# A change to a kernel

A Trainium2 kernel in raw Bass. Each change is traced through the code before it is run; then its result is given, and at the end why.

## The inputs

The reference program's inputs, by name, type and shape:

~~~text
L0_attn_x: float32 [4, 1024, 128]
L0_attn_Wq: float32 [128, 128]
L0_attn_bq: float32 [128]
L0_attn_Wk: float32 [128, 128]
L0_attn_bk: float32 [128]
L0_attn_Wv: float32 [128, 128]
L0_attn_bv: float32 [128]
L0_attn_Wo: float32 [128, 128]
L0_attn_bo: float32 [128]
L0_attn_rel_emb: float32 [32, 16]
L0_ffn_q_node_w: float32 [15, 128]
L0_ffn_q_node_b: float32 [15]
L0_ffn_q_w1: float32 [16, 128, 64]
L0_ffn_q_b1: float32 [16, 64]
L0_ffn_q_w2: float32 [16, 64, 128]
L0_ffn_q_b2: float32 [16, 128]
L0_ffn_k_node_w: float32 [15, 128]
L0_ffn_k_node_b: float32 [15]
L0_ffn_k_w1: float32 [16, 128, 64]
L0_ffn_k_b1: float32 [16, 64]
L0_ffn_k_w2: float32 [16, 64, 128]
L0_ffn_k_b2: float32 [16, 128]
L0_ffn_v_node_w: float32 [15, 128]
L0_ffn_v_node_b: float32 [15]
L0_ffn_v_w1: float32 [16, 128, 64]
L0_ffn_v_b1: float32 [16, 64]
L0_ffn_v_w2: float32 [16, 64, 128]
L0_ffn_v_b2: float32 [16, 128]
L1_attn_Wq: float32 [128, 128]
L1_attn_Wk: float32 [128, 128]
L1_attn_Wv: float32 [128, 128]
L1_ffn_W_r: float32 [128, 128]
L1_ffn_W_k: float32 [128, 128]
L1_ffn_W_v: float32 [128, 128]
L1_ffn_mu_r: float32 [128]
L1_ffn_mu_k: float32 [128]
~~~

## The kernel

This version passes the check below. Parts that the changes do not touch are left out, as marked.

~~~python
from contextlib import ExitStack
import concourse.bass as bass
from concourse import mybir
ALU = mybir.AluOpType
ACT = mybir.ActivationFunctionType
AXX = mybir.AxisListType.X
F32, F32R = mybir.dt.float32, mybir.dt.float32r
BF16 = mybir.dt.bfloat16
P = 128
B = 4
T = 1024
D = 128
HEADS = 16
HD = D // HEADS
NT = B * T // P
TPB = T // P
CH = 512
TPC = CH // P
# ... lines 19 to 21 left out
PARTS = 3
SROWS = PARTS * PARTS * HD
MROW = 96
HSZ = PARTS * HD * T
BUCKETS = 32
MAX_DIST = 128
NEAR = 2 * P
# ... lines 29 to 38 left out
VW = 32
class Mem:
    def __init__(self, nc, ctx, tag):
        self.nc, self.ctx, self.tag = nc, ctx, tag
    def sb(self, name, shape, dt=F32):
        return self.ctx.enter_context(self.nc.sbuf_tensor(f"{self.tag}_{name}", shape, dt))
    def ps(self, name, shape, dt=F32):
        return self.ctx.enter_context(self.nc.psum_tensor(f"{self.tag}_{name}", shape, dt))
    def sem(self, name):
        return self.nc.alloc_semaphore(name=f"{self.tag}_{name}")
class Steps:
    def __init__(self, eng, sem, base=0):
        self.eng, self.sem, self.base, self.n = eng, sem, base, 0
# ... lines 52 to 58 left out
def wait_alone(eng, sem, value, passed):
    eng.wait_ge(sem, value)
    eng.sem_inc(passed, 1)
def load_weights(nc, m, g, ins):
# ... lines 63 to 93 left out
    with nc.Block() as block:
        @block.sync
        def _(sp):
# ... lines 97 to 114 left out
        def _(act):
# ... lines 116 to 145 left out
        def _(pool):
# ... lines 147 to 173 left out
        def _(dve):
            dve.memset(b2f[:, :, :], 0.0).then_inc(zeroed, 1)
            st = Steps(dve, split)
            st.did(dve.memset(g["selT"][:, :], 0.0))
            dve.wait_ge(erow_ready, 1)
            dve.memset(erow[:, 0:P - 1], 0.0).then_inc(erow_ready, 1)
            dve.wait_ge(loaded_b2, 16 * FF)
            dve.wait_ge(zeroed, 1)
            for i in range(PARTS):
                src = b2f if i == 0 else b2d
                st.did(dve.tensor_copy(g["b2p"][:, i, :, :], src[:, :, :]))
                st.settle()
                if i < PARTS - 1:
                    st.did(dve.tensor_tensor(b2d[:, :, :], src[:, :, :], g["b2p"][:, i, :, :], ALU.subtract))
                    st.settle()
        @block.tensor
        def _(pe):
            pe.wait_ge(loaded_rel, 32)
            pe.matmul(psE[0:HEADS, 0:ERW], rel[:, :], onehot[:, :], start=True, stop=True).then_inc(bias_ready, 1)
            pe.wait_ge(made, 10)
            pe.wait_ge(loaded_w, 16 * W_N)
            for i in range(7):
                pe.transpose(psW[:, i, :], wnat[:, i, :], identf[:, :])
            pe.transpose(psN[:, 0:FF * NODES], nodes_nat[:, :], identf[0:FF * NODES, 0:FF * NODES]).then_inc(transposed, 1)
            pe.wait_ge(eb_loaded, 16)
            for i in range(HEADS // 2):
                if i >= 2:
                    pe.wait_ge(flip_taken, i - 1)
                pe.matmul(psF[i % 2][:, :], flip[:, :], ebrev[:, 2 * i:2 * i + 2, :].rearrange("p h q -> p (h q)"), start=True, stop=True).then_inc(flipped, 1)
def pipeline(eng, stages, count=NCH):
    most = max(lag for _, lag in stages)
    start = most + 2 + most % 2
    def step(n, u, static):
        for stage, lag in stages:
            if not static:
                stage(n - lag, (u - lag) % 2, False)
            elif 0 <= n - lag < count:
                stage(n - lag, (u - lag) % 2, n - lag < 2)
# ... lines 212 to 228 left out
        self.passed = m.sem("passed")
# ... lines 230 to 259 left out
def project_heads(nc, m, g, w, biased):
# ... lines 261 to 271 left out
    passed = m.sem("passed_split")
    stored = [m.sem(f"stored{u}") for u in range(2)]
    STORES = 2 * PARTS
    with nc.Block() as block:
        @block.vector
        def _(dve):
# ... lines 278 to 281 left out
            def values(c, u, early):
                dve.wait_ge(qkv_done, c + 1)
                v_all = g["v_all"][:, :, :, :].rearrange("p h (c t) e -> p h c t e", t=TPC)
                for t in range(TPC):
                    vout = v_all[:, :, c, t, :]
                    vin = psV[u][:, t, :].rearrange("p (h e) -> p h e", h=HEADS)
                    if biased:
                        last = dve.tensor_tensor(vout, vin, g["bv"][:, :].rearrange("p (h e) -> p h e", h=HEADS), ALU.add)
                    else:
                        last = dve.tensor_copy(vout, vin)
                last.then_inc(v_taken, 1)
# ... lines 293 to 297 left out
        def _(pool):
            def rests(c, u, early):
                wait_alone(pool, hi_ready, c + 1, passed)
                pool.tensor_tensor(rest[:, u], qk[:, u], parts[u][:, :, 0, :], ALU.subtract).then_inc(rest_ready, 1)
            pipeline(pool, [(rests, 3)])
        @block.scalar
        def _(act):
# ... lines 305 to 330 left out
        def _(pe):
# ... lines 332 to 350 left out
        def _(sp):
            def store(part, ready):
                def run(c, u, early):
                    sp.wait_ge(ready, c + 1)
                    at = (c - u) * (HSZ // 2) + u * CH
                    q = bass.AP(g["q_dram"].tensor, at + part * HD * T, [[B * HSZ, HEADS], [T, HD], [1, CH]])
                    sp.dma_start(q, parts[u][:, 0, part, :]).then_inc(stored[u], 16)
                    k = bass.AP(g["k_dram"].tensor, at + part * T, [[B * HSZ, HEADS], [PARTS * T, HD], [1, CH]])
                    sp.dma_start(k, parts[u][:, 1, part, :]).then_inc(stored[u], 16)
                return run
            pipeline(sp, [(store(0, hi_ready), 0), (store(1, mid_ready), 1), (store(2, lo_ready), 1)])
            for u in range(2):
                sp.wait_ge(stored[u], 16 * STORES * NCH // 2)
def attend_heads(nc, m, g, causal):
    SUMMED = TPB // 2
    ORDER = list(range(TPB)) if causal else [5, 4, 6, 3, 1, 0, 2, 7]
    def sums_before(k):
        return sum(qb < SUMMED for qb in ORDER[:k])
    NG = HEADS * B
    LAG = 3
    ROWS_AT = LAG
    halves = [[h for h in range(2) if (h + 1) * CH > kb * P] for kb in range(TPB)]
    first_unit = [sum(len(x) for x in halves[:kb]) for kb in range(TPB + 1)]
    UNITS = first_unit[-1]
    NS = 3
# ... lines 376 to 381 left out
    qS = [m.sb(f"qS{u}", [P, T], BF16) for u in range(B)]
    kS = [m.sb(f"kS{u}", [P, T], BF16) for u in range(B)]
    probs = [m.sb(f"probs{p}", [P, TPB, T]) for p in range(2)]
    masked = [m.sb(f"masked{p}", [P, TPB, P]) for p in range(2)] if not causal else None
    v_ones = [m.sb(f"v_ones{p}", [P, TPB, VW]) for p in range(2)]
    v_only = [m.sb(f"v_only{p}", [P, TPB, VW]) for p in range(2)] if not causal else None
    ones_only = m.sb("ones_only", [P, VW]) if not causal else None
    mx = m.sb("mx", [P, 2, TPB])
    NMP = 2 if causal else 3
    nm = m.sb("nm", [P, 2, NMP, TPB], BF16)
    mrow = [m.sb(f"mrow{p}", [NMP * TPB, P], BF16) for p in range(2)]
# ... lines 393 to 396 left out
    oT = [m.sb(f"oT{p}", [P, 2 * P]) for p in range(2)]
    psM = [m.ps(f"psM{i}", [P, T]) for i in range(2)]
    psS = [m.ps(f"psS{i}", [P, CH]) for i in range(NS)]
    psO = m.ps("psO", [P, CH])
    psR = psO[0:NMP * TPB, 2 * P:3 * P]
    cleared, pool_ready = m.sem("cleared"), m.sem("pool_ready")
    s_loaded = [m.sem(f"s_loaded{u}") for u in range(B)]
    r_loaded = [m.sem(f"r_loaded{u}") for u in range(B)]
    o_stored = [m.sem(f"o_stored{p}") for p in range(2)]
    maxima_done = m.sem("maxima_done")
    max_taken = m.sem("max_taken")
    nm_hi, nm_ready = m.sem("nm_hi"), m.sem("nm_ready")
    later_done, later_kept = m.sem("later_done"), m.sem("later_kept")
    nm_steps = m.sem("nm_steps")
    rows_done, rows_taken = m.sem("rows_done"), m.sem("rows_taken")
    scores_done = m.sem("scores_done")
    exp_done = m.sem("exp_done")
    near_done = m.sem("near_done")
    v_staged, passed = m.sem("v_staged"), m.sem("passed")
    pv_done, o_taken = m.sem("pv_done"), m.sem("o_taken")
    def program(eng, step):
        for u in range(B):
            step(u, u, u)
        with eng.Fori(1, HEADS - 1) as h:
            for u in range(B):
                step(h * B + u, u, None)
        for u in range(B):
            step(NG - B + u, u, NG - B + u)
    with nc.Block() as block:
        @block.sync
        def _(sp):
            def load_s(n, u):
                q = bass.AP(g["q_dram"].tensor, n * HSZ, [[T, PARTS * HD], [0, PARTS], [1, T]])
                sp.dma_start(qS[u][0:SROWS, :], q).then_inc(s_loaded[u], 16)
                k = bass.AP(g["k_dram"].tensor, n * HSZ, [[0, PARTS], [T, HD * PARTS], [1, T]])
                sp.dma_start(kS[u][0:SROWS, :], k).then_inc(s_loaded[u], 16)
            def load_r(n, u):
                sp.wait_ge(rows_taken, n + 1)
                sp.dma_start(qS[u][MROW:MROW + NMP, :].rearrange("s (q w) -> s q w", w=P), mrow[u % 2][:, :]).then_inc(r_loaded[u], 16)
# ... lines 436 to 440 left out
            def step(n, u, known):
                if known is None or known < NG - 3:
                    if known != 0:
                        sp.wait_ge(scores_done, n * UNITS)
                    load_s(n + 3, (u + 3) % B)
                if known is None or known < NG - 1:
                    load_r(n + 1, (u + 1) % B)
                if known != 0:
                    sp.wait_ge(o_taken, n)
                    sp.dma_start(store_at(n - 1), oT[(u + 1) % 2][:, :]).then_inc(o_stored[(u + 1) % 2], 16)
            def store_at(n):
                return bass.AP(g["o_dram"].tensor, n * (VW * T), [[2 * P, 4], [T, VW], [1, 2 * P]])
# ... lines 453 to 458 left out
        def _(dve):
            for u in range(B):
                dve.memset(qS[u][:, :].bitcast(F32), 0.0)
                dve.memset(kS[u][:, :], 1.0).then_inc(cleared, 1)
            def maxima(n, p, static):
                for k in range(TPB):
                    qb = ORDER[k]
                    dve.wait_ge(maxima_done, n * TPB + k + 1)
                    w = (qb + 1) * P if causal else T
                    if k == 0 and (static is None or static >= 2):
                        dve.wait_ge(nm_ready, n - 1)
                        if not causal:
                            dve.wait_ge(later_done, (n - 1) * SUMMED)
                    dve.tensor_reduce(mx[:, p, qb:qb + 1], psM[k % 2][:, 0:w], AXX, ALU.max, negate=not causal).then_inc(max_taken, 1)
                if not causal:
                    return
                dve.wait_ge(max_taken, (n + 1) * TPB)
                if static is None or static >= 2:
                    dve.wait_ge(rows_done, n - 1)
                dve.tensor_scalar(nm[:, p, 0, :], mx[:, p, :], -1.0, None, ALU.mult).then_inc(nm_hi, 1)
                dve.wait_ge(nm_hi, n + 1)
                dve.scalar_tensor_tensor(nm[:, p, 1, :], mx[:, p, :], -1.0, nm[:, p, 0, :], ALU.mult, ALU.subtract).then_inc(nm_ready, 1)
            for n in range(2):
                maxima(n, n, n)
            def step(n, u, known):
                if known is None or known < NG - 2:
                    maxima(n + 2, u % 2, None if known is None else known + 2)
            program(dve, step)
        @block.gpsimd
        def _(pool):
# ... lines 489 to 495 left out
            pool.memset(mrow[0][:, :], 0.0).then_inc(pool_ready, 1)
            pool.wait_ge(pool_ready, 1)
# ... lines 498 to 500 left out
            pool.memset(v_ones[1][:, :, HD:2 * HD], 1.0).then_inc(pool_ready, 1)
            def stage_v(n, p):
                src = g["v_all"][:, :, :, :].rearrange("p h (b t) e -> p (h b) t e", b=B)[:, n, :, :]
                ins = pool.tensor_copy(v_ones[p][:, :, 0:HD], src)
                if not causal:
                    ins = pool.tensor_copy(v_only[p][:, :, 0:HD], src)
                ins.then_inc(v_staged, 1)
            def minus_maxima(n, p, static):
                st = Steps(pool, nm_steps, n * 3)
                wait_alone(pool, max_taken, (n + 1) * TPB, passed)
                if static is None or static >= 2:
                    wait_alone(pool, rows_done, n - 1, passed)
# ... lines 513 to 518 left out
                pool.tensor_tensor(nm[:, p, 2, :], nm_rest[:, p, :], nm[:, p, 1, :], ALU.subtract).then_inc(nm_ready, 1)
# ... lines 520 to 522 left out
            pool.wait_ge(pool_ready, 2)
# ... lines 524 to 527 left out
            def step(n, u, known):
# ... lines 529 to 532 left out
                for kb in range(TPB):
                    a, z = near(kb)
                    wait_alone(pool, exp_done, n * UNITS + first_unit[kb + 1], passed)
                    if causal:
                        pool.tensor_tensor(probs[p][:, kb, a:z], probs[p][:, kb, a:z], ebias_of(n, u, z - a), ALU.mult).then_inc(near_done, 1)
                    else:
                        if kb == 0 and (known is None or known >= 2):
                            pool.wait_ge(pv_done, n - 1)
                        pool.tensor_tensor(masked[p][:, kb, 0:z - a], probs[p][:, kb, a:z], g["tri"][:, 0:z - a], ALU.mult).then_inc(near_done, 1)
                    if kb == 1 and not causal and more:
                        keep_later(n + 1, 1 - p)
                    if kb == LAG and more:
                        if known != 0:
                            pool.wait_ge(pv_done, n)
                        stage_v(n + 1, 1 - p)
            def ebias_of(n, u, w):
                return g["ebias"][:, n // B if isinstance(n, int) else (n - u) // B, 0:w]
            program(pool, step)
        @block.scalar
        def _(act):
            def take_rows(n, u, static):
                p = u % 2
                act.wait_ge(rows_done, n + 1)
                if static is None or static >= 2:
                    m2 = (u + 2) % B
                    act.wait_ge(r_loaded[m2], (n - 2 - m2 + B) * (16 // B))
                act.activation(mrow[p][:, :], psR, ACT.Copy).then_inc(rows_taken, 1)
            def sum_later(n, k, p, static):
# ... lines 561 to 564 left out
                act.wait_ge(max_taken, n * TPB + k + 1)
# ... lines 566 to 571 left out
            act.wait_ge(pool_ready, 1)
# ... lines 573 to 579 left out
            def take_o(n, p, static):
                act.wait_ge(pv_done, n + 1)
                if static is None or static >= 2:
                    act.wait_ge(o_stored[p], (n - p) * 8)
                act.activation(oT[p][:, :], psO[:, 0:2 * P], ACT.Copy).then_inc(o_taken, 1)
            def step(n, u, known):
                p = u % 2
                for kb in range(TPB):
                    for i, h in enumerate(halves[kb]):
                        a, z = columns(kb, h)
                        unit = first_unit[kb] + i
                        act.wait_ge(scores_done, n * UNITS + unit + 1)
                        if kb == 0 and i == 0 and (known is None or known >= 2):
                            act.wait_ge(pv_done, n - 1)
                        act.activation(probs[p][:, kb, a:z], psS[unit % NS][:, a - h * CH:z - h * CH], ACT.Exp).then_inc(exp_done, 1)
# ... lines 595 to 607 left out
        def _(pe):
            def max_scores(n, u, k, static):
                qb = ORDER[k]
                if static is None or static > 0 or k >= 2:
                    pe.wait_ge(max_taken, n * TPB + k - 1)
                    if not causal and ORDER[k - 2] < SUMMED:
                        pe.wait_ge(later_done, n * SUMMED + (sums_before(k - 1) if k >= 2 else sums_before(TPB + k - 1) - SUMMED))
                if k == 0:
                    pe.wait_ge(s_loaded[u], (n - u + B) * (32 // B))
# ... lines 617 to 623 left out
                last.then_inc(maxima_done, 1)
            def max_rows(n, p, static):
                pe.wait_ge(nm_ready, n + 1)
                if static is None or static > 0:
                    pe.wait_ge(o_taken, n - 1)
                pe.matmul(psR, nm[:, p, :, :].rearrange("p s q -> p (s q)"), g["identb"][:, :], start=True, stop=True).then_inc(rows_done, 1)
            def scores(n, u, kb, static):
                if kb == 0:
                    pe.wait_ge(r_loaded[u], (n - u + B) * (16 // B))
                for i, h in enumerate(halves[kb]):
                    a, z = columns(kb, h)
                    unit = first_unit[kb] + i
                    if static is None or static > 0 or unit >= NS:
                        pe.wait_ge(exp_done, n * UNITS + unit + 1 - NS)
                    masks = causal and i == 0
                    last = pe.matmul(psS[unit % NS][:, a - h * CH:z - h * CH], kS[u][:, kb * P:(kb + 1) * P], qS[u][:, a:z], start=True, stop=not masks)
                    if masks:
                        last = pe.matmul(psS[unit % NS][:, a - h * CH:a - h * CH + P], g["identb"][:, :], g["masknegT"][:, :], start=False, stop=True)
                    last.then_inc(scores_done, 1)
            def values(n, p, kb, static):
                if kb == 0:
                    pe.wait_ge(v_staged, n + 1)
                    pe.wait_ge(rows_taken, min(n + 2, NG) if isinstance(n, int) else n + 2)
                    if static is None or static > 0:
                        pe.wait_ge(o_taken, n)
                if causal:
                    pe.wait_ge(near_done, n * TPB + kb + 1)
                    for c in range(4):
                        out = psO[c * VW:(c + 1) * VW, 0:2 * P]
                        pr = probs[p][:, kb, :].rearrange("p (q w) -> p q w", w=P)
# ... lines 654 to 660 left out
                    if kb == TPB - 1:
                        last.then_inc(pv_done, 1)
                    return
                pe.wait_ge(exp_done, n * UNITS + first_unit[kb + 1])
                pr = probs[p][:, kb, :].rearrange("p (q w) -> p q w", w=P)
                for c in range(4):
                    out = psO[c * VW:(c + 1) * VW, 0:2 * P]
                    if kb == 0 and c == 0:
                        pe.matmul(out.rearrange("p (q w) -> p q w", w=P), ones_only[:, :], pr[:, 0:TPB:TPB - 1, :],
                                  start=True, stop=False, tile_position=(0, 0))
                        pe.matmul(out[:, P:2 * P], v_only[p][:, 0, :], pr[:, TPB - 1, :], start=False, stop=False, tile_position=(0, 0))
                    elif kb < c:
                        pe.matmul(out.rearrange("p (q w) -> p q w", w=P), v_ones[p][:, kb, :], pr[:, c:TPB - c:TPB - 1 - 2 * c, :],
                                  start=kb == 0, stop=False, tile_position=(0, c * VW))
                    elif kb >= TPB - 1 - c:
                        pe.matmul(out[:, P:2 * P], ones_only[:, :], pr[:, TPB - 1 - c, :], start=False, stop=False, tile_position=(0, c * VW))
                    else:
                        pe.matmul(out[:, P:2 * P], v_ones[p][:, kb, :], pr[:, TPB - 1 - c, :], start=False, stop=False, tile_position=(0, c * VW))
                    if 0 < c == kb:
                        pe.matmul(out[:, 0:P], ones_only[:, :], pr[:, c, :], start=False, stop=False, tile_position=(0, c * VW))
                if kb < TPB - 1:
                    return
                pe.wait_ge(near_done, (n + 1) * TPB)
                for half in range(2):
                    for c in range(4):
                        qb = TPB - 1 - c if half else c
                        last = pe.matmul(psO[c * VW:(c + 1) * VW, half * P:(half + 1) * P], v_only[p][:, qb, :], masked[p][:, qb, :],
                                         start=False, stop=half == 1, tile_position=(0, c * VW))
                last.then_inc(pv_done, 1)
            pe.wait_ge(cleared, 1)
            for n in range(2):
                for qb in range(TPB):
                    max_scores(n, n, qb, n)
                if n == 0:
                    max_rows(0, 0, 0)
            def step(n, u, known):
                p = u % 2
                for kb in range(TPB):
                    scores(n, u, kb, known)
                    if known is None or known < NG - 2:
                        max_scores(n + 2, (u + 2) % B, kb, None)
                    if kb == ROWS_AT and (known is None or known < NG - 1):
                        max_rows(n + 1, 1 - p, None if known is None or known else 0)
                    if kb == LAG + 1:
                        values(n, p, 0, known)
                    if kb > LAG:
                        values(n, p, kb - LAG, known)
                    if kb < LAG and known != 0:
                        values(n - 1, 1 - p, kb - LAG + TPB, None if known is None else known - 1)
# ... lines 710 to 715 stand in the diff
        self.den = m.sb("den", [P, B * T * HEADS // P])
        self.rden = m.sb("rden", [P, B * T * HEADS // P])
        self.num = [m.sb(f"num{i}", [P, T]) for i in range(2)]
        self.inv = [m.sb(f"inv{i}", [P, T]) for i in range(2)]
        self.den_loaded, self.rden_ready, self.rden_stored = m.sem("den_loaded"), m.sem("rden_ready"), m.sem("rden_stored")
        self.loaded = [m.sem(f"heads_loaded{i}") for i in range(B)]
        self.att_ready = m.sem("att_ready")
    def reciprocals(self, dve):
        dve.wait_ge(self.den_loaded, 16)
        dve.reciprocal(self.rden[:, :], self.den[:, :]).then_inc(self.rden_ready, 1)
    def divide(self, pool, c, u, att):
        b = c // CPB
        num, inv = (t[b % 2][:, :].rearrange("p (c q w) -> p c q w", q=2, w=P) for t in (self.num, self.inv))
        for k in range(TPC):
            at = k if u == 0 else TPC - 1 - k
            last = pool.tensor_tensor(att[:, u, k, :], num[:, at, u, :], inv[:, at, u, :], ALU.mult)
        last.then_inc(self.att_ready, 1)
    def load(self, sp):
        g, o, r = self.g, self.g["o_dram"].tensor, self.g["r_dram"].tensor
        half = T // 2
        sp.dma_start(self.den[:, :], bass.AP(o, HD * T, [[VW * T, HEADS * B], [half, 2], [1, half]])).then_inc(self.den_loaded, 16)
        for b in range(2):
            self.load_num(sp, b)
        sp.wait_ge(self.rden_ready, 1)
        sp.dma_start(bass.AP(r, 0, [[half, P], [1, half]]), self.rden[:, :]).then_inc(self.rden_stored, 16)
        sp.wait_ge(self.rden_stored, 16)
        for b in range(B):
# ... lines 743 to 745 left out
            sp.dma_start(self.inv[b % 2][:, :], bass.AP(r, b * T, [[B * T, HEADS], [0, HD], [1, T]])).then_inc(self.loaded[b], 16)
    def load_num(self, sp, b):
        o = self.g["o_dram"].tensor
        sp.dma_start(self.num[b % 2][:, :], bass.AP(o, b * (VW * T), [[B * VW * T, HEADS], [T, HD], [1, T]])).then_inc(self.loaded[b], 16)
def add_projected(nc, m, g):
# ... lines 751 to 766 left out
    route_steps, cleared, lows_done = m.sem("route_steps"), m.sem("cleared"), m.sem("lows_done")
    ROUTE = 3 + DEPTH
    with nc.Block() as block:
        @block.sync
        def _(sp):
            gather.load(sp)
        @block.gpsimd
        def _(pool):
# ... lines 775 to 784 left out
            def low_part(c):
                pool.wait_ge(xnT_ready, 2 * c + 2)
                pool.tensor_tensor(g["x_lo"][:, c * CH:(c + 1) * CH], xnT_now[:, c % 2, :], g["x_hi"][:, c * CH:(c + 1) * CH].bitcast(F32),
                                   ALU.subtract).then_inc(lows_done, 1)
# ... lines 789 to 800 left out
        def _(dve):
            dve.memset(sel[:, :, :, :], 0.0).then_inc(cleared, 1)
            gather.reciprocals(dve)
            def add(c, u, early):
# ... lines 805 to 808 left out
                wait_alone(dve, added, c + 1, norm.passed)
# ... lines 810 to 842 left out
        def _(act):
            def root(c, u, early):
                norm.take_root(act, c, u)
            def turned(c, u, early):
                act.wait_ge(transposed, c + 1)
                if not early:
                    act.wait_ge(noded, c - 1)
                    act.wait_ge(lows_done, c - 1)
                act.activation(xnT_now[:, u, :], psT[u][:, :], ACT.Copy).then_inc(xnT_ready, 1)
                act.activation(g["x_hi"][:, bass.ds(c * CH, CH)], psT[u][:, :], ACT.Copy).then_inc(xnT_ready, 1)
            def selected(c, u, early):
                act.wait_ge(sel_turned, c + 1)
                act.activation(g["selT"][:, bass.ds(c * CH, CH)], psL[:, :], ACT.Copy).then_inc(sel_taken, 1)
            pipeline(act, [(turned, 2), (root, 1), (selected, 4)])
        @block.tensor
        def _(pe):
# ... lines 859 to 887 left out
def trees(nc, m, g):
# ... lines 889 to 896 left out
    psO = [m.ps(f"psO{i}", [P, CH]) for i in range(2)]
# ... lines 898 to 904 left out
    LAG = 3
    def split_weights(eng, f, k):
        src = g["w1"][:, f, :] if k == 0 else g["w2"][:, f, :, :].rearrange("p m o -> p (m o)")
        hi, lo = wp[f % 2][k]
        eng.tensor_copy(hi[:, :], src).then_inc(w_hi[f][k], 1)
        eng.wait_ge(w_hi[f][k], 1)
        eng.tensor_tensor(lo[:, :], src, hi[:, :].bitcast(F32), ALU.subtract).then_inc(w_lo[f][k], 1)
    with nc.Block() as block:
        def rounds(eng, body, start=None):
# ... lines 914 to 923 left out
        def _(pool):
            split_weights(pool, 0, 1)
            for f in range(1, FF):
                if f >= 2:
                    pool.wait_ge(used, (f - 1) * NCH * HID)
                for k in range(2):
                    split_weights(pool, f, k)
        @block.tensor
        def _(pe):
# ... lines 933 to 935 left out
            def body(f, b, u, first):
# ... lines 937 to 939 left out
                for i in range(HID + LAG):
# ... lines 941 to 953 left out
                    if i >= LAG:
# ... lines 955 to 962 left out
                        pe.matmul(psO[u][:, :], w2_hi[:, rows], hid_lo[j % NH][:, :], start=False, stop=j == HID - 1).then_inc(used, 1)
# ... lines 964 to 971 left out
        def _(act):
            def body(f, b, u, first):
                c = b * CPB + u + f * NCH
                for i in range(HID):
                    n = c * HID + i
                    act.wait_ge(hidden_done, n + 1)
                    if not first or i >= 2:
                        act.wait_ge(lo_ready, n - 1)
                    if not first or i >= NH:
                        act.wait_ge(used, n - NH + 1)
                    act.activation(hid[i % 2][:, :], psH[i % NP][:, :], ACT.Relu, bias=g["b1"][:, f, i:i + 1])
                    act.activation(hid_hi[i % NH][:, :], psH[i % NP][:, :], ACT.Relu, bias=g["b1"][:, f, i:i + 1]).then_inc(hid_ready, 1)
            rounds(act, body)
        @block.vector
        def _(dve):
# ... lines 987 to 1007 left out
def attend_wide(nc, m, g):
    SC = float(D) ** -0.5
    qs = m.sb("qs", [P, T])
    probs = [m.sb(f"probs{i}", [P, T]) for i in range(2)]
    turned = [m.sb(f"turned{i}", [P, T]) for i in range(2)]
    mx, nmx, den, rden = m.sb("mx", [P, 2]), m.sb("nmx", [P, 2]), m.sb("den", [P, 2]), m.sb("rden", [P, 2])
    psS = [m.ps(f"psS{i}", [P, T]) for i in range(2)]
    psT = m.ps("psT", [P, 2, CH])
    psY = m.ps("psY", [P, CH])
    q_staged, scored, max_taken, shift_ready = m.sem("q_staged"), m.sem("scored"), m.sem("max_taken"), m.sem("shift_ready")
    exp_done, flipped, valued, added, rden_ready = (m.sem(n) for n in ("exp_done", "flipped", "valued", "added", "rden_ready"))
# ... lines 1019 to 1023 left out
    with nc.Block() as block:
        @block.tensor
        def _(pe):
# ... lines 1027 to 1067 left out
        def _(pool):
            def body(b, first):
                if not first:
                    pool.wait_ge(scored, b * TPB)
                pool.tensor_copy(qs[:, :], g["qkT"][:, 0, bass.ds(b * T, T)]).then_inc(q_staged, 1)
            batches(pool, body)
        @block.vector
        def _(dve):
            def body(b, first):
                def shift(qb):
# ... lines 1078 to 1082 left out
                    if not first or qb >= 2:
                        dve.wait_ge(exp_done, n - 1)
                    dve.tensor_scalar(nmx[:, p:p + 1], mx[:, p:p + 1], -SC, None, ALU.mult).then_inc(shift_ready, 1)
# ... lines 1086 to 1089 left out
                def finish(qb):
# ... lines 1091 to 1097 left out
                    dve.scalar_tensor_tensor(g["x"][:, b * TPB + qb, :], psY[:, 0:D], rden[:, p:p + 1], g["x"][:, b * TPB + qb, :],
                                             ALU.mult, ALU.add).then_inc(added, 1)
# ... lines 1100 to 1108 left out
        def _(act):
            def body(b, first):
                def exponentials(qb):
# ... lines 1112 to 1117 left out
                    act.activation(probs[p][:, :], psS[p][:, :], ACT.Exp, bias=nmx[:, p:p + 1], scale=SC,
                                   accum_out=den[:, p:p + 1]).then_inc(exp_done, 1)
                exponentials(0)
                for qb in range(TPB):
# ... lines 1122 to 1125 left out
                    act.activation(turned[qb % 2][:, 0:CH], psT[:, 0, :], ACT.Copy).then_inc(flip_taken[0], 1)
# ... lines 1127 to 1129 left out
def finish_layers(nc, m, g, out):
# ... lines 1131 to 1145 left out
    psR = [m.ps(f"psR{u}", [P, CH]) for u in range(2)]
# ... lines 1147 to 1152 left out
    with nc.Block() as block:
        @block.sync
        def _(sp):
            gather.load(sp)
            for c in range(NCH):
                sp.wait_ge(out_ready, c + 1)
                dst = bass.AP(out.tensor, c * (CH * D), [[D, P], [P * D, TPC], [1, D]])
                sp.dma_start(dst, res[:, c % 2, :, :]).then_inc(out_stored[c % 2], 16)
            for u in range(2):
                sp.wait_ge(out_stored[u], 16 * NCH // 2)
        @block.gpsimd
        def _(pool):
# ... lines 1165 to 1170 left out
            def squares(c, u):
# ... lines 1172 to 1174 left out
                pool.tensor_tensor(kact[:, u, :], krelu[:, u, :], krelu[:, u, :], ALU.mult).then_inc(kact_ready, 1)
# ... lines 1176 to 1189 left out
        def _(dve):
            dve.tensor_scalar(omm[:, :], g["mu"][:, :], -1.0, 1.0, ALU.mult, ALU.add).then_inc(mu_ready, 1)
# ... lines 1192 to 1218 left out
            def gated_values(c, u):
# ... lines 1220 to 1223 left out
                dve.tensor_tensor(gated[:, u, :], psV[u][:, :], gate[:, u, :], ALU.mult).then_inc(gated_ready, 1)
# ... lines 1225 to 1236 left out
        def _(act):
            def root(c, u, early):
                norm.take_root(act, c, u)
            def turned(c, u, early):
# ... lines 1241 to 1244 left out
                act.activation(xT[u][:, 1:1 + CH], psT[u][:, :], ACT.Copy).then_inc(xT_ready, 1)
# ... lines 1246 to 1252 left out
            def gates(c, u, early):
# ... lines 1254 to 1260 left out
                act.activation(gate[:, u, :], psR[u][:, :], ACT.Sigmoid).then_inc(gate_ready, 1)
            pipeline(act, [(earlier, 3), (gates, 4), (turned, 2), (root, 1)])
        @block.tensor
        def _(pe):
# ... lines 1265 to 1300 left out
def build(nc, ins, out, phases=99):
    ctx = ExitStack()
    with ctx:
        gm = Mem(nc, ctx, "g")
        g = {
            "x": gm.sb("x", [P, NT, D]),
            "identf": gm.sb("identf", [P, P]), "identb": gm.sb("identb", [P, P], BF16),
            "w_a": gm.sb("w_a", [P, 4, D]), "w_c": gm.sb("w_c", [P, 3, D]), "w_d": gm.sb("w_d", [P, 3, D]),
            "node_wT": gm.sb("node_wT", [P, FF * NODES]), "node_b": gm.sb("node_b", [P, FF * NODES]),
            "bias_qk": gm.sb("bias_qk", [P, 2]), "bv": gm.sb("bv", [P, D]), "bo": gm.sb("bo", [P, D]),
            "mu": gm.sb("mu", [P, 2]), "b1": gm.sb("b1", [P, FF, HID]),
            "tri": gm.sb("tri", [P, NEAR]), "maskneg": gm.sb("maskneg", [P, P], BF16),
            "masknegT": gm.sb("masknegT", [P, P], BF16),
            "q_dram": nc.dram_tensor("q_parts", [HEADS, B, PARTS, HD, T], BF16, kind="Internal").ap(),
            "k_dram": nc.dram_tensor("k_parts", [HEADS, B, HD, PARTS, T], BF16, kind="Internal").ap(),
            "o_dram": nc.dram_tensor("head_outputs", [HEADS, B, VW, T], F32, kind="Internal").ap(),
            "r_dram": nc.dram_tensor("reciprocals", [HEADS, B, T], F32, kind="Internal").ap(),
            "erow_dram": nc.dram_tensor("bias_rows", [HEADS, ERW], F32, kind="Internal").ap(),
        }
        def phase(tag, f, *args):
            with nc.cleanup_on_exit(), ExitStack() as own:
                f(nc, Mem(nc, own, tag), g, *args)
        g["w1"], g["w2"] = gm.sb("w1", [P, FF, LEAVES * LW]), gm.sb("w2", [P, FF, HID, D])
        g["b2p"] = gm.sb("b2p", [P, PARTS, FF, D], BF16)
        g["leafx"] = gm.sb("leafx", [P, FF * LEAVES * LW], BF16)
        g["selT"] = gm.sb("selT", [P, B * T], BF16)
        with ExitStack() as one:
            m1 = Mem(nc, one, "one")
            g["ebias"] = m1.sb("ebias", [P, HEADS, NEAR])
# ... lines 1330 to 1336 stand in the diff
            m2 = Mem(nc, two, "two")
            g["x_hi"], g["x_lo"] = m2.sb("x_hi", [P, B * T], F32R), m2.sb("x_lo", [P, B * T], F32R)
            g["qkT"], g["v_tok"] = m2.sb("qkT", [P, 2, B * T]), m2.sb("v_tok", [P, NT, D])
            phase("route", add_projected)
            phase("trees", trees)
            phase("wide", attend_wide)
        with ExitStack() as three:
            m3 = Mem(nc, three, "three")
            g["v_all"] = m3.sb("v_all", [P, HEADS, B * TPB, HD])
            g["later"] = m3.sb("later", [P, HEADS * B, TPB // 2, 2])
            phase("proj3", project_heads, g["w_c"], False)
            phase("heads3", attend_heads, False)
            phase("finish", finish_layers, out)
def bucket_onehot():
    import numpy as np
    n = np.arange(P + NEAR) - (P - 1)
    near = np.maximum(n, 0)
    exact = BUCKETS // 2
    ratio = np.log(np.maximum(near, 1).astype(np.float32) / np.float32(exact)) / np.float32(np.log(MAX_DIST / exact))
    large = np.minimum(exact + (ratio * np.float32(BUCKETS - exact)).astype(np.int32), BUCKETS - 1)
    bucket = np.where(near < exact, near, large)
    table = (np.arange(BUCKETS)[:, None] == bucket[None, :]).astype(np.float32)
    table[BUCKETS - 1] -= 1.0
    return table
_INS = ['L0_attn_x', 'L0_attn_Wq', 'L0_attn_bq', 'L0_attn_Wk', 'L0_attn_bk', 'L0_attn_Wv', 'L0_attn_bv', 'L0_attn_Wo',
# ... lines 1362 to 1381 left out
~~~

## The check

Each version is built for the chip and then run in the instruction-level simulator with its race detector on. The run must end, and the outputs must be finite and agree with the reference within bounds. A version can fail by a data race, a semaphore race, a deadlock, NaN or inf, wrong values, a read of memory that it has not written, or a refusal by the build. The simulator fills memory that was never written with NaN and refuses most reads of bytes that still belong to an earlier tile. The race detector takes semaphore waits and drains, with what follows from them, as order. Queue order serves between TensorE's matmuls and transposes, except in the row-tile case below; on another engine it does not order a compute instruction's write after an earlier compute instruction's read, whatever the distance. It also counts as data races, when nothing orders them, two engines on one PSUM bank and 32-partition quadrant, reads included; two matmuls from different row tiles of one tiling mode into one bank and quadrant; and two Pool instructions in which different Q7 cores both read or both write the same 16 partitions, the cores being counted from each operand's start partition. A wait on an engine's compute instruction covers its earlier compute instructions. Most reads of SBUF or PSUM bytes last written under another tensor's name are refused, padding included.

## Change 1, to the kernel above

~~~diff
--- before.py
+++ after.py
@@ -710,6 +710,246 @@
             program(pe, step)
             for kb in range(TPB - LAG, TPB):
                 values(NG - 1, 1, kb, NG - 1)
+def attend_causal(nc, m, g):
+    NG = HEADS * B
+    NS = 3
+    PIECES = [[(0, 0, 512)], [(0, 512, 512)], [(1, 128, 512)], [(1, 640, 384), (7, 896, 128)], [(2, 256, 512)],
+              [(2, 768, 256), (6, 768, 256)], [(3, 384, 512)], [(3, 896, 128), (5, 640, 384)], [(4, 512, 512)]]
+    UNITS = len(PIECES)
+    assert UNITS % NS == 0
+    ORDER = [7, 0, 6, 1, 5, 2, 4, 3]
+    NEAR_ORDER = [0, 1, 7, 2, 6, 3, 5, 4]
+    NEAR_AFTER = [0, 2, 3, 4, 5, 6, 7, 8]
+    VALUES = [[(0, 0), (1, 0), (2, 0), (3, 0), (0, 1), (1, 1), (2, 1), (3, 1), (0, 2), (0, 3), (1, 2), (2, 3)],
+              [(3, 2), (2, 2), (0, 4), (1, 3), (0, 5), (1, 4), (3, 3), (2, 4), (0, 6), (1, 5), (2, 5), (0, 7), (1, 6), (3, 4)]]
+    ROWS_AT, VALUES_AT = 1, (4, 7)
+    NMP = 2
+    def place(kb, qb):
+        for unit, pieces in enumerate(PIECES):
+            at = unit * CH
+            for of, first, count in pieces:
+                if of == kb and first <= qb * P < first + count:
+                    return at + qb * P - first
+                at += count
+        raise AssertionError((kb, qb))
+    def near_width(kb):
+        return min(NEAR, T - kb * P)
+    qS = [m.sb(f"qS{u}", [P, T], BF16) for u in range(B)]
+    kS = [m.sb(f"kS{u}", [P, T], BF16) for u in range(B)]
+    probs = [m.sb(f"probs{p}", [P, UNITS * CH]) for p in range(2)]
+    v_ones = [m.sb(f"v_ones{p}", [P, TPB, VW]) for p in range(2)]
+    mx = m.sb("mx", [P, 2, TPB])
+    nm = m.sb("nm", [P, 2, NMP, TPB], BF16)
+    mrow = [m.sb(f"mrow{p}", [NMP * TPB, P], BF16) for p in range(2)]
+    oT = [m.sb(f"oT{p}", [P, 2 * P]) for p in range(2)]
+    psM = [m.ps(f"psM{i}", [P, T]) for i in range(2)]
+    psS = [m.ps(f"psS{i}", [P, CH]) for i in range(NS)]
+    psO = m.ps("psO", [P, CH])
+    psR = psO[0:NMP * TPB, 2 * P:3 * P]
+    cleared, pool_ready = m.sem("cleared"), m.sem("pool_ready")
+    s_loaded = [m.sem(f"s_loaded{u}") for u in range(B)]
+    r_loaded = [m.sem(f"r_loaded{u}") for u in range(B)]
+    o_stored = [m.sem(f"o_stored{p}") for p in range(2)]
+    maxima_done, max_taken = m.sem("maxima_done"), m.sem("max_taken")
+    nm_hi, nm_ready = m.sem("nm_hi"), m.sem("nm_ready")
+    rows_done, rows_taken = m.sem("rows_done"), m.sem("rows_taken")
+    scores_done, exp_done, near_done = m.sem("scores_done"), m.sem("exp_done"), m.sem("near_done")
+    v_staged, passed = m.sem("v_staged"), m.sem("passed")
+    pv_done, o_taken = m.sem("pv_done"), m.sem("o_taken")
+    def program(eng, step):
+        for u in range(B):
+            step(u, u, u)
+        with eng.Fori(1, HEADS - 1) as h:
+            for u in range(B):
+                step(h * B + u, u, None)
+        for u in range(B):
+            step(NG - B + u, u, NG - B + u)
+    def upto(known, ahead):
+        return known is None or known < NG - ahead
+    with nc.Block() as block:
+        @block.sync
+        def _(sp):
+            def load_s(n, u):
+                q = bass.AP(g["q_dram"].tensor, n * HSZ, [[T, PARTS * HD], [0, PARTS], [1, T]])
+                sp.dma_start(qS[u][0:SROWS, :], q).then_inc(s_loaded[u], 16)
+                k = bass.AP(g["k_dram"].tensor, n * HSZ, [[0, PARTS], [T, HD * PARTS], [1, T]])
+                sp.dma_start(kS[u][0:SROWS, :], k).then_inc(s_loaded[u], 16)
+            def load_r(n, u):
+                sp.wait_ge(rows_taken, n + 1)
+                sp.dma_start(qS[u][MROW:MROW + NMP, :].rearrange("s (q w) -> s q w", w=P), mrow[u % 2][:, :]).then_inc(r_loaded[u], 16)
+            def store_at(n):
+                return bass.AP(g["o_dram"].tensor, n * (VW * T), [[2 * P, 4], [T, VW], [1, 2 * P]])
+            for n in range(3):
+                sp.wait_ge(cleared, n + 1)
+                load_s(n, n)
+            sp.wait_ge(cleared, B)
+            load_r(0, 0)
+            def step(n, u, known):
+                if upto(known, 3):
+                    if known != 0:
+                        sp.wait_ge(scores_done, n * UNITS)
+                    load_s(n + 3, (u + 3) % B)
+                if upto(known, 1):
+                    load_r(n + 1, (u + 1) % B)
+                if known != 0:
+                    sp.wait_ge(o_taken, n)
+                    sp.dma_start(store_at(n - 1), oT[(u + 1) % 2][:, :]).then_inc(o_stored[(u + 1) % 2], 16)
+            program(sp, step)
+            sp.wait_ge(o_taken, NG)
+            sp.dma_start(store_at(NG - 1), oT[1][:, :]).then_inc(o_stored[1], 16)
+            for p in range(2):
+                sp.wait_ge(o_stored[p], 16 * NG // 2)
+        @block.vector
+        def _(dve):
+            for u in range(B):
+                dve.memset(qS[u][:, :].bitcast(F32), 0.0)
+                dve.memset(kS[u][:, :], 1.0).then_inc(cleared, 1)
+            def maxima(n, p, static):
+                for k in range(TPB):
+                    qb = ORDER[k]
+                    dve.wait_ge(maxima_done, n * TPB + k + 1)
+                    if k == 0 and (static is None or static >= 2):
+                        dve.wait_ge(nm_ready, n - 1)
+                    dve.tensor_reduce(mx[:, p, qb:qb + 1], psM[k % 2][:, 0:(qb + 1) * P], AXX, ALU.max).then_inc(max_taken, 1)
+                dve.wait_ge(max_taken, (n + 1) * TPB)
+                if static is None or static >= 2:
+                    dve.wait_ge(rows_done, n - 1)
+                dve.tensor_scalar(nm[:, p, 0, :], mx[:, p, :], -1.0, None, ALU.mult).then_inc(nm_hi, 1)
+                dve.wait_ge(nm_hi, n + 1)
+                dve.scalar_tensor_tensor(nm[:, p, 1, :], mx[:, p, :], -1.0, nm[:, p, 0, :], ALU.mult, ALU.subtract).then_inc(nm_ready, 1)
+            for n in range(2):
+                maxima(n, n, n)
+            def step(n, u, known):
+                if upto(known, 2):
+                    maxima(n + 2, u % 2, None if known is None else known + 2)
+            program(dve, step)
+        @block.gpsimd
+        def _(pool):
+            for p in range(2):
+                pool.memset(v_ones[p][:, :, :], 0.0)
+            pool.memset(mrow[0][:, :], 0.0).then_inc(pool_ready, 1)
+            pool.wait_ge(pool_ready, 1)
+            pool.memset(v_ones[0][:, :, HD:2 * HD], 1.0)
+            pool.memset(v_ones[1][:, :, HD:2 * HD], 1.0).then_inc(pool_ready, 1)
+            def stage_v(n, p):
+                src = g["v_all"][:, :, :, :].rearrange("p h (b t) e -> p (h b) t e", b=B)[:, n, :, :]
+                pool.tensor_copy(v_ones[p][:, :, 0:HD], src).then_inc(v_staged, 1)
+            def ebias_of(n, u, w):
+                return g["ebias"][:, n // B if isinstance(n, int) else (n - u) // B, 0:w]
+            pool.wait_ge(pool_ready, 2)
+            stage_v(0, 0)
+            def step(n, u, known):
+                p = u % 2
+                for kb, unit in zip(NEAR_ORDER, NEAR_AFTER):
+                    wait_alone(pool, exp_done, n * UNITS + unit + 1, passed)
+                    a, w = place(kb, kb), near_width(kb)
+                    pool.tensor_tensor(probs[p][:, a:a + w], probs[p][:, a:a + w], ebias_of(n, u, w), ALU.mult).then_inc(near_done, 1)
+                if upto(known, 1):
+                    if known != 0:
+                        pool.wait_ge(pv_done, n)
+                    stage_v(n + 1, 1 - p)
+            program(pool, step)
+        @block.scalar
+        def _(act):
+            def take_rows(n, u, static):
+                p = u % 2
+                act.wait_ge(rows_done, n + 1)
+                if static is None or static >= 2:
+                    m2 = (u + 2) % B
+                    act.wait_ge(r_loaded[m2], (n - 2 - m2 + B) * (16 // B))
+                act.activation(mrow[p][:, :], psR, ACT.Copy).then_inc(rows_taken, 1)
+            def take_o(n, p, static):
+                act.wait_ge(pv_done, n + 1)
+                if static is None or static >= 2:
+                    act.wait_ge(o_stored[p], (n - p) * 8)
+                act.activation(oT[p][:, :], psO[:, 0:2 * P], ACT.Copy).then_inc(o_taken, 1)
+            act.wait_ge(pool_ready, 1)
+            take_rows(0, 0, 0)
+            def step(n, u, known):
+                p = u % 2
+                for unit in range(UNITS):
+                    act.wait_ge(scores_done, n * UNITS + unit + 1)
+                    if unit == 0 and (known is None or known >= 2):
+                        act.wait_ge(pv_done, n - 1)
+                    act.activation(probs[p][:, unit * CH:(unit + 1) * CH], psS[unit % NS][:, :], ACT.Exp).then_inc(exp_done, 1)
+                    if unit == ROWS_AT and upto(known, 1):
+                        take_rows(n + 1, (u + 1) % B, None if known is None else known + 1)
+                if known != 0:
+                    take_o(n - 1, 1 - p, None if known is None else known - 1)
+            program(act, step)
+            take_o(NG - 1, 1, NG - 1)
+        @block.tensor
+        def _(pe):
+            def max_scores(n, u, k, static):
+                qb = ORDER[k]
+                if static is None or static > 0 or k >= 2:
+                    pe.wait_ge(max_taken, n * TPB + k - 1)
+                if k == 0:
+                    pe.wait_ge(s_loaded[u], (n - u + B) * (32 // B))
+                w = (qb + 1) * P
+                for h in range(-(-w // CH)):
+                    a, z = h * CH, min((h + 1) * CH, w)
+                    pe.matmul(psM[k % 2][:, a:z], qS[u][0:MROW, qb * P:(qb + 1) * P], kS[u][0:MROW, a:z], start=True, stop=z < w)
+                pe.matmul(psM[k % 2][:, w - P:w], g["identb"][:, :], g["maskneg"][:, :], start=False, stop=True).then_inc(maxima_done, 1)
+            def max_rows(n, p, static):
+                pe.wait_ge(nm_ready, n + 1)
+                if static is None or static >= 3:
+                    pe.wait_ge(o_taken, n - 2)
+                pe.matmul(psR, nm[:, p, :, :].rearrange("p s q -> p (s q)"), g["identb"][:, :], start=True, stop=True).then_inc(rows_done, 1)
+            def scores(n, u, unit, static):
+                if unit == 0:
+                    pe.wait_ge(r_loaded[u], (n - u + B) * (16 // B))
+                if static is None or static > 0 or unit >= NS:
+                    pe.wait_ge(exp_done, n * UNITS + unit + 1 - NS)
+                at = 0
+                for kb, first, count in PIECES[unit]:
+                    diagonal = first == kb * P
+                    last = pe.matmul(psS[unit % NS][:, at:at + count], kS[u][:, kb * P:(kb + 1) * P], qS[u][:, first:first + count],
+                                     start=True, stop=not diagonal)
+                    if diagonal:
+                        last = pe.matmul(psS[unit % NS][:, at:at + P], g["identb"][:, :], g["masknegT"][:, :], start=False, stop=True)
+                    at += count
+                last.then_inc(scores_done, 1)
+            def values(n, p, part):
+                if part == 0:
+                    pe.wait_ge(v_staged, n + 1)
+                    pe.wait_ge(near_done, (n + 1) * TPB)
+                    pe.wait_ge(rows_taken, min(n + 2, NG) if isinstance(n, int) else n + 2)
+                    if not isinstance(n, int) or n > 0:
+                        pe.wait_ge(o_taken, n)
+                pr = probs[p][:, :]
+                for c, kb in VALUES[part]:
+                    out = psO[c * VW:(c + 1) * VW, 0:2 * P]
+                    far = place(kb, TPB - 1 - c)
+                    if kb <= c:
+                        a = place(kb, c)
+                        last = pe.matmul(out.rearrange("p (q w) -> p q w", w=P), v_ones[p][:, kb, :],
+                                         bass.AP(pr.tensor, a, [list(pr.ap[0]), [far - a, 2], [1, P]]),
+                                         start=kb == 0, stop=False, tile_position=(0, c * VW))
+                    else:
+                        last = pe.matmul(out[:, P:2 * P], v_ones[p][:, kb, :], pr[:, far:far + P],
+                                         start=False, stop=kb == TPB - 1 - c, tile_position=(0, c * VW))
+                if part == 1:
+                    last.then_inc(pv_done, 1)
+            pe.wait_ge(cleared, 1)
+            for n in range(2):
+                for k in range(TPB):
+                    max_scores(n, n, k, n)
+                if n == 0:
+                    max_rows(0, 0, 0)
+            def step(n, u, known):
+                p = u % 2
+                for unit in range(UNITS):
+                    scores(n, u, unit, known)
+                    if unit < TPB and upto(known, 2):
+                        max_scores(n + 2, (u + 2) % B, unit, None)
+                    if unit == ROWS_AT and upto(known, 1):
+                        max_rows(n + 1, 1 - p, None if known is None else known + 1)
+                    if unit in VALUES_AT and known != 0:
+                        values(n - 1, 1 - p, VALUES_AT.index(unit))
+            program(pe, step)
+            for part in range(2):
+                values(NG - 1, 1, part)
 class Gather:
     def __init__(self, nc, m, g):
         self.g = g
@@ -1330,7 +1570,7 @@
             g["v_all"] = m1.sb("v_all", [P, HEADS, B * TPB, HD])
             phase("setup", load_weights, ins)
             phase("proj1", project_heads, g["w_a"], True)
-            phase("heads1", attend_heads, True)
+            phase("heads1", attend_causal)
         if phases < 3:
             return
         with ExitStack() as two:
~~~

### Trace

1. Hunks, in order.
 - Hunk 1 adds `attend_causal`. It packs scores into nine 512-column units (`PIECES`) and `probs` of [128, 4608]. PSUM is `psM`, `psS`, `psO`, with `psR = psO[0:16, 256:384]`. It defines its own semaphores and the constants `ROWS_AT, VALUES_AT = 1, (4, 7)`.
 - `values` is split into two parts, both run one head late, inside the next head's step.
 - Hunk 2 makes phase `heads1` call `attend_causal`, with `g["ebias"]`, `g["v_all"]`, `g["maskneg"]` and `g["masknegT"]` as inputs.

2. Space. `probs` takes 2 × 18432 bytes per partition against 2 × 32768 before, so SBUF shrinks. PSUM is 2 × 2 banks for `psM`, 3 for `psS` and 1 for `psO`, which makes 8 of 8, the old count.

3. Does `PIECES` cover every causal block?
 - kb 0 is in units 0 and 1; kb 1 in unit 2 (128..640) and unit 3 (640..1024); kb 2 in units 4 and 5; kb 3 in units 6 and 7.
 - kb 4 is in unit 8, kb 5 in unit 7 at +128, kb 6 in unit 5 at +256, kb 7 in unit 3 at +384.
 - Each unit totals 512 columns, so `act.activation(..., psS[unit % NS][:, :], ACT.Exp)` reads only written columns.

4. Two groups with `start=True` share a bank in units 3, 5 and 7. Does the second clear harm the first? The Trainium skill's PSUM page says the start flag clears bits and not data. The first piece there is never diagonal and is complete after one matmul; the second piece's mask matmul follows its own start. The values survive.

5. Near blocks. `NEAR_ORDER` [0,1,7,2,6,3,5,4] with `NEAR_AFTER` [0,2,3,4,5,6,7,8] names the unit holding each diagonal. For kb 5, `place(5,5)` = 3584+128 = 3712, width 256, inside unit 7. For kb 7, `place` = 1536+384 = 1920, width 128. The products are ordered after their exponentials by `wait_alone(pool, exp_done, n * UNITS + unit + 1, passed)`.

6. `VALUES` coverage. c=0 gets kb 0..7, c=1 gets 0..6, c=2 gets 0,1,3,2,4,5, and c=3 gets 0..4. Every kb=0 entry comes first in its quadrant with `start=True` over all 256 columns. In the strided operand, c=1, kb=1 gives a=1024, far=1536+128=1664, step 640; c=3, kb=3 gives 3072 and 3200. All steps are positive and inside the row, with dim 0 taken from `pr.ap[0]`.

7. Could `max_rows`, with `start=True` in the `psO` bank, wipe quadrant 0's open sums? It is issued at unit 1, and `values` at units 4 and 7 of the same step. The group opens and closes between two `max_rows`, in TensorE program order, so no partial sum is overwritten.

8. Is `max_rows` ordered after ACT's earlier reads of the bank? `max_rows(n+1)` waits `o_taken` ≥ n-1, which covers `take_o(n-2)`, the last output in the bank. The previous `take_rows(n)` is covered through `r_loaded[u]`, awaited by `scores(n, u, 0)`: that DMA was issued after `rows_taken` reached n+1.

9. Is `values` ordered after ACT's read of the newest rows? The bank is shared: `psR` occupies partitions 0..15 of `psO`, and c=0 writes partitions 0..31. In step n the PE issues `max_rows(n+1)` at unit 1, bringing `rows_done` to n+2. ACT answers after its unit 1 exponential with `take_rows(n+1)`, bringing `rows_taken` to n+2. At unit 4 the PE calls `values(n-1, 1-p, 0)`, whose argument is one head earlier. Its wait `pe.wait_ge(rows_taken, ... n + 2)` therefore asks for n+1 only, which covers rows(n) and not rows(n+1).

10. Numbers for step 1. `max_rows(2)` makes `rows_done` 3. `values(0)` waits `rows_taken` ≥ 2, already met by `take_rows(1)` in step 0. `take_rows(2)` would make it 3. A middle step 20: `max_rows(21)`, then `values(19)` waits 21 while `take_rows(21)` makes 22.

11. Does another wait supply the order?
 - `scores(n, u, 4)` waits `exp_done` ≥ 9n+4+1-3 = 9n+2, meaning exponentials 0 and 1 of step n. ACT issues `take_rows` after exponential 1, so it is not covered; 9n+3 is first asked for at unit 5, after part 0.
 - `max_scores(n+2, ..., 4)` waits `max_taken` ≥ 8(n+2)+3, a DVE count. DVE waits only on PE counts (`maxima_done`, `rows_done`) and its own.
 - `near_done` ≥ 8n belongs to head n-1; `v_staged` ≥ n was reached in Pool's earlier steps.
 - `o_taken` ≥ n-1 is `take_o(n-2)`, on ACT before step n.
 - `r_loaded` awaited so far in the step is for head n, not n+1.
 None implies `take_rows(n+1)`.

12. Consequence. ACT's `act.activation(mrow[p][:, :], psR, ACT.Copy)` reads bank `psO`, quadrant 0, while TensorE may write columns 0..255 of the same bank and quadrant. The columns are disjoint, but the PSUM page guards by bank × quadrant, and the check counts such a pair as a race. ACT queues the read right after exponential 1, just when the PE is released towards unit 4.

13. Deadlock? `take_rows(n+1)` needs `max_rows(n+1)`, issued before units 2 and 3; that needs `nm_ready` n+2, from maxima whose scores the PE issued in step n-1. `values(n-1)` needs `near_done` from Pool's previous step. `take_o(n-1)` at the end of ACT's step needs part 1 at unit 7, whose preceding scores need only exponentials up to unit 4. No cycle shows.

14. Other reuse. ACT's overwrite of `probs[p]` waits `pv_done` ≥ n-1, covering head n-2. `stage_v(n+1)` waits `pv_done` ≥ n, covering head n-1 in the same `v_ones`. `load_s(n+3)` waits `scores_done` ≥ 9n, covering head n-1 in that slot. All three are ordered.

15. Weighing. Addressing, coverage, flags and progress hold on paper. The fault is the `rows_taken` threshold, left at the argument's n+2 while `values` moved a step later than `max_rows`. It recurs in each step that has both calls, starting at step 1, and no printed wait closes it. The forecast is a PSUM bank race between TensorE's value matmuls and ACT's row copy.

Verdict before the run: it fails with a data race (chance of passing: 8 in 100).

### Result

The version failed with a data race.

~~~text
PsumBankConflict: PSUM bank conflict (core 0): PE WRITE(heads1_psO) and the earlier Activation READ(heads1_psO) both use PSUM bank 7, partitions 0-31, and nothing orders them: the earlier instruction is Activation instruction #95 and engine PE is only synchronized with Activation instructions through #94.
Prior Instruction I-1887 : ACT Activation wait:S[heads1_r_loaded0]>=16 out=[dt.bfloat16@heads1_mrow0_set:[[128, 16], [1, 128]]] in=[dt.float32@heads1_psO_set+256:[[512, 16], [1, 128]], 0, 1, 0] func=ActivationFunctionType.Copy  update:S[heads1_rows_taken]++1
Current Instruction I-2425 :  PE Matmult wait:S[heads1_rows_taken]>=2 out=[dt.float32@heads1_psO_set:[[512, 32], [1, 256]]] in=[dt.float32@heads1_probs0_set:[[4608, 128], [896, 2], [1, 128]], dt.float32@heads1_v_ones0_set:[[256, 128], [1, 32]]] start_tensor_calc=True stop_tensor_calc=False tile_size=(128, 32) tile_position=(0, 0) 
~~~

## Trying a fix

Step 9 found this fault. PE's `wait:S[heads1_rows_taken]>=2` belongs to `values(0, 0, 0)` in step 1. Activation's #95, with `heads1_r_loaded0>=16` and `heads1_mrow0`, is `take_rows(2, 2, 2)`, which brings that count to 3. The threshold must be one higher, still capped at NG.

~~~diff
--- before.py
+++ after.py
@@ -915,5 +915,5 @@
                     pe.wait_ge(v_staged, n + 1)
                     pe.wait_ge(near_done, (n + 1) * TPB)
-                    pe.wait_ge(rows_taken, min(n + 2, NG) if isinstance(n, int) else n + 2)
+                    pe.wait_ge(rows_taken, min(n + 3, NG) if isinstance(n, int) else n + 3)
                     if not isinstance(n, int) or n > 0:
                         pe.wait_ge(o_taken, n)
~~~

`values(n-1)` now waits for n+2, the count after `take_rows(n+1)`. That copy needs only `max_rows` at unit 1, exponential 1 and an older row load, all issued before unit 4, so no cycle appears. The cap gives NG for the last two heads. Part 1 follows part 0 on both engines' order. Space is unchanged. The remaining risk is a second fault that the first one hid; the other reuse waits recount correctly. Chance of passing: 89 in 100.

The patched version passed the check.

The pass confirms that the raised threshold orders the value matmuls behind the newest row copy, and no second fault showed; the patched version was not run on a chip. It cures the fault with one wait and gives up only the racing overlap of part 0 with that copy. In the forecast, "Part 1 follows part 0 on both engines' order" is false: both parts are matmuls on TensorE alone. The printed waits suggest one other mend, which was not run: with part 0 at unit 5, it would follow that unit's score wait, 9n + 3, and so exponential 2, which ACT issues after the copy.

## Why change 1 failed

The deciding rule, from the message and the Trainium skill's PSUM page, is one bank and 32-partition quadrant, even at disjoint columns. Before the change, `values(n, p, 0, known)` ran in the same step as `max_rows(n + 1, ...)`, so a threshold of n + 2 covered that copy. By that page an overlap on a chip raises a collision error and can corrupt the read; not run.

The trace in hindsight. Steps 9 to 11 decided it, and they hold: the unit 4 score wait, 9n + 2, stops at exponential 1, which for step 1 is `exp_done` 11 and fits the message's #94 and #95. The patched version's pass bears out steps 3 to 8, 13 and 14 under this checker: placement, coverage, flags, progress and the other reuse raised no objection. `max_rows` was left as it was. For `max_rows` of head 1, step 8's `r_loaded` route alone orders the previous row copy, so the pass bears it out there. From head 3 on, the raised wait in the step before gives the same order, so the pass does not test that route alone.

To carry over. When a consumer is moved to a later software-pipeline step but shares a PSUM bank and quadrant with a producer that stays put, recount each wait threshold written in its own index against the newest access already issued to that bank.
